# A change to a kernel

A Trainium2 kernel in Tile for eight cores. Each change is traced through the code before it is run; then its result is given, and at the end why.

## The reference

~~~python
import numpy as np
import jax
import jax.numpy as jnp
def _softmax(x, axis=-1):
    return jax.nn.softmax(x, axis=axis)
def _gelu(x):
    return jax.nn.gelu(x, approximate=True)
def _silu(x):
    return jax.nn.silu(x)
def _sigmoid(x):
    return jax.nn.sigmoid(x)
def _layernorm(x, axis=-1, eps=1e-05):
    m = jnp.mean(x, axis=axis, keepdims=True)
    v = jnp.var(x, axis=axis, keepdims=True)
    return (x - m) / jnp.sqrt(v + eps)
def _scatter_add(tgt, idx, src, axis=0):
    return tgt.at[idx].add(src)
def _segment_sum(src, seg, n):
    return jax.ops.segment_sum(src, seg, n)
kernel_name = 'mk_seq_postln_d1_jaxref_r8_bfee4a'
def setup_float32(seed: int=0):
    np.random.seed(seed)
    _w = jnp.asarray
    def _L0_attn_setup():
        import jax, jax.numpy as jnp
        import numpy as np
        B, L, D, H = (2, 256, 128, 16)
        C = D // H
        SCALE = 1.0 / np.sqrt(D).astype(np.float32)
        key = jax.random.key(0)
        ks = jax.random.split(key, 5)
        return {'x': jax.random.normal(ks[0], (B, L, D), dtype=jnp.float32), 'w_qkv': jax.random.normal(ks[1], (3 * D, D), dtype=jnp.float32) * (1.0 / np.sqrt(D)), 'b_qkv': jax.random.normal(ks[2], (3 * D,), dtype=jnp.float32) * 0.02, 'w_o': jax.random.normal(ks[3], (D, D), dtype=jnp.float32) * (1.0 / np.sqrt(D)), 'b_o': jax.random.normal(ks[4], (D,), dtype=jnp.float32) * 0.02}
    _L0_attn_in = _L0_attn_setup()
    def _L0_ffn_setup():
        import jax, jax.numpy as jnp
        import numpy as np
        NUM_EXPERTS = 8
        N_EMBD = 128
        D_FF = 4 * N_EMBD
        B, S = (4, 256)
        key = jax.random.key(0)
        ks = jax.random.split(key, 6)
        x = jax.random.normal(ks[0], (B, S, N_EMBD), dtype=jnp.float32)
        gate_w = jax.random.normal(ks[1], (N_EMBD, NUM_EXPERTS), dtype=jnp.float32) * 0.02
        w1 = jax.random.normal(ks[2], (NUM_EXPERTS, N_EMBD, D_FF), dtype=jnp.float32) * 0.02
        b1 = jnp.zeros((NUM_EXPERTS, D_FF), dtype=jnp.float32)
        w2 = jax.random.normal(ks[3], (NUM_EXPERTS, D_FF, N_EMBD), dtype=jnp.float32) * 0.02
        b2 = jnp.zeros((NUM_EXPERTS, N_EMBD), dtype=jnp.float32)
        return {'x': x, 'gate_w': gate_w, 'w1': w1, 'b1': b1, 'w2': w2, 'b2': b2}
    _L0_ffn_in = _L0_ffn_setup()
    _d = {'L0_attn_x': _L0_attn_in['x'], 'L0_attn_w_qkv': _L0_attn_in['w_qkv'], 'L0_attn_b_qkv': _L0_attn_in['b_qkv'], 'L0_attn_w_o': _L0_attn_in['w_o'], 'L0_attn_b_o': _L0_attn_in['b_o'], 'L0_ffn_gate_w': _L0_ffn_in['gate_w'], 'L0_ffn_w1': _L0_ffn_in['w1'], 'L0_ffn_b1': _L0_ffn_in['b1'], 'L0_ffn_w2': _L0_ffn_in['w2'], 'L0_ffn_b2': _L0_ffn_in['b2']}
    _x0 = _d['L0_attn_x']
    _d['L0_attn_x'] = jax.random.normal(jax.random.fold_in(jax.random.key(0), 1), (8, 512, 128), dtype=_x0.dtype)
    del _x0
    return _d
def reference_float32(L0_attn_x, L0_attn_w_qkv, L0_attn_b_qkv, L0_attn_w_o, L0_attn_b_o, L0_ffn_gate_w, L0_ffn_w1, L0_ffn_b1, L0_ffn_w2, L0_ffn_b2):
    def _L0_attn_ref(x, w_qkv, b_qkv, w_o, b_o):
        import jax, jax.numpy as jnp
        import numpy as np
        B, L, D, H = (2, 256, 128, 16)
        C = D // H
        SCALE = 1.0 / np.sqrt(D).astype(np.float32)
        b, l, d = x.shape
        h, c = (H, d // H)
        qkv = jnp.einsum('bld,ed->ble', x, w_qkv) + b_qkv
        q, k, v = jnp.split(qkv, 3, axis=-1)
        q = q.reshape(b, l, h, c)
        k = k.reshape(b, l, h, c)
        v = v.reshape(b, l, h, c)
        attn = jax.nn.softmax(jnp.einsum('blhc,bmhc->bhlm', q, k) * SCALE, axis=-1)
        heads = jnp.einsum('bhlm,bmhc->blhc', attn, v).reshape(b, l, d)
        return jnp.einsum('bld,ed->ble', heads, w_o) + b_o + x
    def _L0_ffn_ref(x, gate_w, w1, b1, w2, b2):
        import jax, jax.numpy as jnp
        import numpy as np
        NUM_EXPERTS = 8
        N_EMBD = 128
        D_FF = 4 * N_EMBD
        B, S = (4, 256)
        Bb, Ss, D = x.shape
        x_flat = x.reshape(-1, D)
        router_logits = x_flat @ gate_w
        router_probs = jax.nn.softmax(router_logits, axis=-1)
        expert_idx = jnp.argmax(router_probs, axis=-1)
        expert_w = jnp.take_along_axis(router_probs, expert_idx[:, None], axis=1)[:, 0]
        out = jnp.zeros_like(x_flat)
        for e in range(NUM_EXPERTS):
            h = jax.nn.gelu(x_flat @ w1[e] + b1[e], approximate=False)
            y = h @ w2[e] + b2[e]
            sel = expert_idx == e
            out = out + jnp.where(sel, expert_w, 0.0)[:, None] * y
        return out.reshape(Bb, Ss, D)
    x = L0_attn_x
    x = _layernorm(x + _L0_attn_ref(x, L0_attn_w_qkv, L0_attn_b_qkv, L0_attn_w_o, L0_attn_b_o), axis=-1)
    x = _layernorm(x + _L0_ffn_ref(x, L0_ffn_gate_w, L0_ffn_w1, L0_ffn_b1, L0_ffn_w2, L0_ffn_b2), axis=-1)
    return x
_drawn_inputs = setup_float32
def setup_float32(seed=0):
    import zlib
    import numpy as np
    out = dict(_drawn_inputs(seed))
    spreads = {'L0_ffn_b1': (0.0, 0.8), 'L0_ffn_b2': (0.0, 0.477)}
    factors = {'L0_attn_b_qkv': 4.89,
     'L0_attn_b_o': 5.421,
     'L0_ffn_gate_w': 3.068,
     'L0_ffn_w1': 6.179,
     'L0_ffn_w2': 5.617}
    for name, (base, spread) in spreads.items():
        noise = np.random.default_rng([zlib.crc32(name.encode()), seed]).standard_normal(out[name].shape)
        drawn = base * np.exp(spread * noise) if base else spread * noise
        out[name] = jnp.asarray(drawn.astype(out[name].dtype))
    for name, factor in factors.items():
        out[name] = (out[name] * factor).astype(out[name].dtype)
    return out
def setup_inputs():
    return {k: jnp.asarray(v).astype(jnp.bfloat16) for k, v in setup_float32(0).items()}
def reference(**inputs):
    out = reference_float32(**{k: v.astype(jnp.float32) for k, v in inputs.items()})
    return jax.tree.map(lambda v: v.astype(jnp.bfloat16), out)
~~~

## The kernel

This version passes the check below.

~~~python
import numpy as np
import concourse.bass as bass
import concourse.tile as tile
from concourse import mybir
from concourse.libnrt import get_dma_mask_from_physical, PhysicalAddress, ArmIdentity
BF = mybir.dt.bfloat16
F16 = mybir.dt.float16
F32 = mybir.dt.float32
I32 = mybir.dt.int32
U32 = mybir.dt.uint32
AF = mybir.ActivationFunctionType
OP = mybir.AluOpType
AX = mybir.AxisListType
ET = mybir.EngineType
SCALE = float(1.0 / np.sqrt(128.0))
EPS = 1e-5
CAP = 96
NS = 3
CAPB = 64
SAFE = 36.0
def input_shard_spec():
    return {"L0_attn_x": (("core_a", "core_b", "hbm"), None, None)}
def phys_of(arm, logical):
    for k in range(128):
        a = ArmIdentity(arm.node_id_4 * 128 + k, n=512 if arm.node_id_4 else 128)
        if a.logical == logical:
            return k
    raise AssertionError
def kernel(tc, ins, outs):
    nc = tc.nc
    out = outs[0]
    x = ins["L0_attn_x"]
    wqkv, bqkv = ins["L0_attn_w_qkv"], ins["L0_attn_b_qkv"]
    wo, bo = ins["L0_attn_w_o"], ins["L0_attn_b_o"]
    gw, w1, b1, w2, b2 = (ins["L0_ffn_" + k] for k in ("gate_w", "w1", "b1", "w2", "b2"))
    ar = np.arange(128)
    cf = np.zeros((128, 3 * 128 + 4 + 8 + 8 + 8 + 4), np.float32)
    cf[:, 0:128] = np.eye(128)
    cf[:, 128:256] = ar[:, None] < ar[None, :]
    cf[:, 256:384] = (ar[:, None] // 8) == (ar[None, :] // 8)
    for i in range(4):
        cf[:, 384 + i] = ((ar // 8) % 4 == i)
    for e in range(8):
        cf[:, 388 + e] = ar + CAP * e
        cf[0, 396 + e] = CAP * e
        cf[0, 404 + e] = CAPB * e
    for b in range(4):
        cf[:, 412 + b] = ar + 128 * b
    cf_d = nc.inline_tensor(cf, name="constf")
    from contextlib import ExitStack
    with ExitStack() as st:
        P1 = st.enter_context(tc.tile_pool(name="p1", bufs=1))
        PW = st.enter_context(tc.tile_pool(name="pw", bufs=3))
        PP = st.enter_context(tc.tile_pool(name="pp", bufs=8))
        psS = st.enter_context(tc.tile_pool(name="psS", bufs=2, space=bass.MemoryType.PSUM))
        psN = st.enter_context(tc.tile_pool(name="psN", bufs=2, space=bass.MemoryType.PSUM))
        psM = st.enter_context(tc.tile_pool(name="psM", bufs=2, space=bass.MemoryType.PSUM))
        nc.scalar.preload_act_table_set("natural_log_exp_and_others")
        def T(shape, dt, name):
            return P1.tile(shape, dt, name=name)
        x_sb = T([128, 4, 128], BF, "x_sb")
        nc.sync.dma_start(out=x_sb[:], in_=x[0].rearrange("(p t) d -> p t d", p=128))
        wq_sb = T([128, 3, 128], BF, "wq_sb")
        nc.scalar.dma_start(out=wq_sb[:], in_=wqkv[:, :].rearrange("(t p) d -> p t d", p=128))
        bq_sb = T([128, 3], BF, "bq_sb")
        nc.sync.dma_start(out=bq_sb[:], in_=bqkv[:].rearrange("(t p) -> p t", p=128))
        cst = T([128, 416], F32, "cst")
        nc.sync.dma_start(out=cst[:], in_=cf_d[:, :])
        wo_sb = T([128, 128], BF, "wo_sb")
        nc.sync.dma_start(out=wo_sb[:], in_=wo[:, :])
        gw_sb = T([128, 8], BF, "gw_sb")
        nc.sync.dma_start(out=gw_sb[:], in_=gw[:, :])
        bo_sb = T([128, 1], BF, "bo_sb")
        nc.sync.dma_start(out=bo_sb[:], in_=bo[:].rearrange("(e o) -> e o", o=1))
        w1_sb = T([128, 8, 512], BF, "w1_sb")
        w10 = T([128, 8, 512], BF, "w10")
        nc.sync.dma_start(out=w1_sb[:], in_=w1[:, :, :].rearrange("e p f -> p e f"))
        nc.sync.dma_start(out=w10[:], in_=w1[:, 0:1, :].rearrange("e o f -> o e f").broadcast_to([128, 8, 512]))
        w1p = T([128, 8, 512], BF, "w1p")
        w2_sb = T([128, 8, 4, 128], BF, "w2_sb")
        b2_sb = T([8, 128], BF, "b2_sb")
        b2B = T([128, 4, 128], BF, "b2B")
        ysb = T([128, 8, 128], BF, "ysb")
        iof = T([128, 128], F32, "iof")
        idb = T([128, 128], BF, "idb")
        z32 = T([128, 512], BF, "z32")
        onz = T([128, 4, 32], BF, "onz")
        vz = T([128, 4, 4, 128], BF, "vz")
        mhalf = T([128, 3], F32, "mhalf")
        ebase = T([128, 8], F32, "ebase")
        onesb = T([128, 128], BF, "onesb")
        ones16 = T([128, 128], F16, "ones16")
        onesA = T([128, 128], F16, "onesA")
        eid = T([128, NS, 128], F16, "eid")
        onr = T([128, 128], BF, "onr")
        iota8 = T([128, 8], U32, "iota8")
        iosl = T([128, 8 * CAP], F16, "iosl")
        sid = T([128, 8, 128], F16, "sid")
        sidB = T([128, 4, 128], F16, "sidB")
        posB = T([128, 128], F16, "posB")
        lands = [T([128, 8, 2, 128], BF, f"land{k}") for k in range(2)]
        bqf = T([128, 3], F32, "bqf")
        bm0 = T([128, 1], F32, "bm0")
        def transp(dst, srcs, copy, pool=None, tag="m"):
            ps = (pool or psM).tile([128, 512], BF, name="ps_t", tag=tag)
            for n, s in enumerate(srcs):
                nc.tensor.transpose(ps[:, n * 128:(n + 1) * 128], s, idb[:])
            copy(dst, ps[:, 0:128 * len(srcs)])
        x1b = T([128, 5, 128], BF, "x1b")
        xT = T([128, 512], BF, "xT")
        wT = T([128, 384], BF, "wT")
        qT = T([128, 512], BF, "qT")
        kT = T([128, 512], BF, "kT")
        kTm = T([128, 4, 512], BF, "kTm")
        with tc.manual_schedule(engines={ET.Activation, ET.PE, ET.DVE, ET.Pool}):
            nc.gpsimd.iota(iof[:], pattern=[[1, 128]], base=0, channel_multiplier=-1, allow_small_or_imprecise_dtypes=True)
            nc.vector.memset(z32[:], 0.0)
            nc.vector.tensor_scalar(idb[:], iof[:], 0.0, None, op0=OP.is_equal)
            warm = psS.tile([128, 2, 512], F32, name="S")
            def warm_up(n, w):
                for _ in range(n):
                    nc.tensor.matmul(warm[:, 0, 0:w], lhsT=z32[:, 0:128], rhs=z32[:, 0:w], start=True, stop=True)
            warm_up(4, 512)
            nc.gpsimd.memset(vz[:].rearrange("p a b c -> p (a b c)").bitcast(U32), 0)
            nc.gpsimd.tensor_copy(bqf[:], bq_sb[:])
            nc.vector.memset(onz[:], 0.0)
            for i in range(4):
                nc.vector.memset(onz[:, i, 8 * i:8 * i + 8], 1.0)
            nc.vector.memset(mhalf[:], -0.5)
            nc.vector.memset(ebase[:], float(np.e))
            nc.vector.memset(onesb[:], 1.0)
            nc.vector.memset(ones16[:], 1.0)
            nc.vector.memset(x1b[:, :, 0:1], 1.0)
            nc.vector.memset(onr[:], 0.0)
            nc.vector.memset(onesA[:], 1.0)
            nc.vector.memset(onesA[:, CAP:CAP + 1], 0.0)
            nc.vector.memset(eid[:], 0.0)
            nc.vector.memset(onr[0:1, :], 1.0)
            nc.vector.memset(onr[32:33, :], 1.0)
            nc.gpsimd.tensor_tensor(bm0[:], bqf[:, 1:2], cst[:, 384:385], op=OP.mult)
            transp(xT[:], [x_sb[:, t, :] for t in range(4)], nc.vector.tensor_copy, psN, "nd")
            warm_up(1, 256)
            transp(wT[:, 128:256], [wq_sb[:, 1, :]], nc.scalar.copy)
            transp(wT[:, 0:128], [wq_sb[:, 0, :]], nc.scalar.copy, psN, "nd")
            warm_up(2, 256)
            psk = [psM.tile([128, 256], F32, name="ps_k0", tag="m") for _ in range(2)]
            for h in range(2):
                nc.tensor.matmul(psk[h][:], lhsT=wT[:, 128:256], rhs=xT[:, 256 * h:256 * h + 256], start=True, stop=True)
            psq = psN.tile([128, 512], F32, name="ps_q", tag="nd")
            nc.tensor.matmul(psq[:], lhsT=wT[:, 0:128], rhs=xT[:], start=True, stop=True)
            warm_up(4, 256)
            nc.vector.tensor_scalar(kTm[:, 0, 0:256], psk[0][:], bqf[:, 1:2], cst[:, 384:385], op0=OP.add, op1=OP.mult)
            nc.scalar.activation(kTm[:, 0, 256:512], psk[1][:], AF.Identity, bias=bm0[:], scale=cst[:, 384:385])
            nc.scalar.activation(qT[:, 0:128], psq[:, 0:128], AF.Identity, bias=bqf[:, 0:1])
            for h in range(2):
                nc.vector.tensor_scalar(kT[:, 256 * h:256 * h + 256], psk[h][:], bqf[:, 1:2], None, op0=OP.add)
            transp(wT[:, 256:384], [wq_sb[:, 2, :]], nc.vector.tensor_copy, psN, "nd")
        nc.sync.dma_start(out=w2_sb[:], in_=w2[:, :, :].rearrange("e (c p) d -> p e c d", p=128))
        nc.sync.dma_start(out=b2_sb[:], in_=b2[:, :])
        nc.sync.dma_start(out=ysb[CAP:CAP + 1], in_=b2[:, :].rearrange("(o e) d -> o e d", o=1))
        for k in range(2):
            nc.sync.dma_start(out=b2B[64 * k:64 * k + 64],
                              in_=b2[:, :].rearrange("(o e k) d -> o e k d", o=1, k=2)[:, :, k].broadcast_to([64, 4, 128]))
        def keep_warm(nd, n, first=False):
            for k in range(n):
                nc.tensor.matmul(nd[:, 256:512], lhsT=z32[:, 0:128], rhs=z32[:, 0:256], start=first, stop=first,
                                 skip_group_check=True)
        def v_proj():
            psv = psM.tile([128, 512], F32, name="ps_v", tag="m")
            for mc in range(4):
                sl = slice(mc * 128, (mc + 1) * 128)
                nc.tensor.matmul(psv[:, sl], lhsT=xT[:, sl], rhs=wT[:, 256:384], start=True, stop=True)
            nc.vector.tensor_scalar(kTm[:, 1, :], kT[:], cst[:, 385:386], None, op0=OP.mult)
            for i in range(4):
                src = psv[:].rearrange("p (m j c) -> p m j c", m=4, j=4)[:, :, :, 8 * i:8 * i + 8]
                dst = vz[:, i].rearrange("p m (j c) -> p m j c", j=4)[:, :, :, 8 * i:8 * i + 8]
                nc.vector.tensor_copy(dst, src)
                if i < 2:
                    nc.vector.tensor_scalar(kTm[:, i + 2, :], kT[:], cst[:, 386 + i:387 + i], None, op0=OP.mult)
            nc.vector.tensor_scalar(qT[:, 128:512], psq[:, 128:512], bqf[:, 0:1], None, op0=OP.add)
        WG = T([128, 136], BF, "WG")
        WGl = T([128, 8], BF, "WGl")
        XG = T([128, 136], BF, "XG")
        brow = T([128, 136], BF, "brow")
        gwf = T([128, 8], F32, "gwf")
        gwh = T([128, 8], BF, "gwh")
        gwl = T([128, 8], BF, "gwl")
        XGl = T([128, 8], BF, "XGl")
        trib = T([128, 128], BF, "trib")
        blkb = T([128, 128], BF, "blkb")
        id16 = T([128, 128], F16, "id16")
        baser = T([128, 2, 8], BF, "baser")
        flag = T([128, 1], I32, "flag")
        fb = T([128, 1], F32, "fb")
        sq = T([128, 2, 512], BF, "sq")
        mm = T([128, 2], F32, "mm")
        bd = T([128, 1], F32, "bd")
        def pool_w1(es):
            for e in es:
                nc.gpsimd.tensor_tensor(w1p[:, e, :], w1_sb[:, e, :], w10[:, e, :], op=OP.subtract)
        def pool_a():
            nc.gpsimd.memset(brow[:], 0.0)
            nc.gpsimd.tensor_scalar(XG[:, 0:128], cst[:, 0:128], 2.0, None, op0=OP.mult)
            nc.gpsimd.iota(iota8[:], pattern=[[1, 8]], base=0, channel_multiplier=0, allow_small_or_imprecise_dtypes=True)
            nc.gpsimd.iota(iosl[:], pattern=[[1, 8 * CAP]], base=0, channel_multiplier=0, allow_small_or_imprecise_dtypes=True)
            nc.gpsimd.iota(sid[:], pattern=[[CAP, 8], [0, 128]], base=0, channel_multiplier=1, allow_small_or_imprecise_dtypes=True)
            nc.gpsimd.iota(sid[CAP:CAP + 1], pattern=[[1, 8], [0, 128]], base=0, channel_multiplier=0, allow_small_or_imprecise_dtypes=True)
            nc.gpsimd.iota(sidB[:], pattern=[[128, 4], [0, 128]], base=0, channel_multiplier=1, allow_small_or_imprecise_dtypes=True)
            nc.gpsimd.tensor_copy(trib[:], cst[:, 128:256])
            nc.gpsimd.tensor_copy(baser[:].rearrange("p a b -> p (a b)"), cst[:, 396:412])
            nc.gpsimd.tensor_copy(id16[:], cst[:, 0:128])
            nc.gpsimd.tensor_copy(blkb[:], cst[:, 256:384])
            nc.gpsimd.tensor_tensor(sq[:, 0, :], qT[:], qT[:], op=OP.mult)
            nc.gpsimd.tensor_tensor(sq[:, 1, :], kT[:], kT[:], op=OP.mult)
            pool_w1(range(5))
        def pool_b():
            pool_w1(range(5, 8))
            nc.sync.dma_start(out=w1p[0:1], in_=b1[:, :].rearrange("(o e) f -> o e f", o=1))
        def pool_c():
            for ld in lands:
                nc.gpsimd.memset(ld[:].rearrange("p a b c -> p (a b c)").bitcast(U32), 0)
        def derived_a():
            transp(WG[:, 0:128], [wo_sb[:]], nc.vector.tensor_copy)
            psg = psM.tile([128, 8], F32, name="ps_gm", tag="m")
            nc.tensor.matmul(psg[:], lhsT=onesb[:], rhs=gw_sb[:], start=True, stop=True)
            nc.vector.scalar_tensor_tensor(gwf[:], psg[:], -1.0 / 128, gw_sb[:], op0=OP.mult, op1=OP.add)
            nc.vector.tensor_copy(gwh[:], gwf[:])
            nc.vector.tensor_tensor(gwl[:], gwf[:], gwh[:], op=OP.subtract)
            nc.vector.tensor_scalar(XG[:, 128:136], gwh[:], 2.0, None, op0=OP.mult)
            nc.vector.tensor_scalar(XGl[:], gwl[:], 2.0, None, op0=OP.mult)
        def derived_b():
            psg = psM.tile([128, 8], F32, name="ps_wg", tag="m")
            nc.tensor.matmul(psg[:], lhsT=wo_sb[:], rhs=gwh[:], start=True, stop=False)
            nc.tensor.matmul(psg[:], lhsT=wo_sb[:], rhs=gwl[:], start=False, stop=True)
            nc.vector.tensor_copy(WG[:, 128:136], psg[:])
            nc.vector.tensor_tensor(WGl[:], psg[:], WG[:, 128:136], op=OP.subtract)
        def derived_c():
            psb = psM.tile([1, 136], F32, name="ps_br", tag="m")
            kw = dict(skip_group_check=True)
            nc.tensor.matmul(psb[:, 0:128], lhsT=bo_sb[:], rhs=idb[:], start=True, stop=False, **kw)
            nc.tensor.matmul(psb[:, 128:136], lhsT=bo_sb[:], rhs=gwh[:], start=False, stop=False, **kw)
            nc.tensor.matmul(psb[:, 128:136], lhsT=bo_sb[:], rhs=gwl[:], start=False, stop=False, **kw)
            nc.tensor.matmul(psb[:, 128:136], lhsT=bq_sb[:, 2:3], rhs=WGl[:], start=False, stop=False, **kw)
            nc.tensor.matmul(psb[:], lhsT=bq_sb[:, 2:3], rhs=WG[:], start=False, stop=True, **kw)
            nc.vector.tensor_copy(brow[0:1, :], psb[:])
            nc.vector.tensor_tensor(brow[32:33, :], psb[:], brow[0:1, :], op=OP.subtract)
        def guard(n):
            ps = psM.tile([128, 512], F32, name="ps_bd", tag="m")
            nc.tensor.matmul(ps[:], lhsT=blkb[:], rhs=sq[:, n, :], start=True, stop=True)
            nc.vector.tensor_reduce(mm[:, n:n + 1], ps[:], axis=AX.X, op=OP.max)
            if n == 1:
                nc.vector.tensor_tensor(bd[:], mm[:, 0:1], mm[:, 1:2], op=OP.mult)
        def guard_diag():
            db = T([128, 128], BF, "db")
            nc.vector.tensor_scalar(db[:], idb[:], bd[:], None, op0=OP.mult)
            return db
        def guard_flag(db):
            ps2 = psM.tile([128, 128], F32, name="ps_bd2", tag="m")
            nc.tensor.matmul(ps2[:], lhsT=onesb[:], rhs=db[:], start=True, stop=True)
            bm = T([128, 1], F32, "bm")
            nc.vector.tensor_reduce(bm[:], ps2[:], axis=AX.X, op=OP.max)
            nc.vector.tensor_scalar(fb[:], bm[:], (SAFE / SCALE) ** 2, None, op0=OP.is_gt)
        headsT = T([128, 512], BF, "headsT")
        x1 = T([128, 5, 128], F32, "x1")
        pw_ = T([128, 5], F32, "pw_")
        oh = T([128, 5, 8], BF, "oh")
        yos = [T([128, 2, 128], BF, f"yo{k}") for k in range(2)]
        yf = T([128, 4, 128], BF, "yf")
        perm = T([128, NS, 8 * CAP], BF, "perm")
        posT = T([128, NS * 128], F16, "posT")
        permB = T([128, 512], BF, "permB")
        permTB = T([128, 4, 128], BF, "permTB")
        xsB = T([128, 512], BF, "xsB")
        ysB = T([128, 4, 128], BF, "ysB")
        def qk(u):
            c, i, jp = u // 8, (u // 2) % 4, u % 2
            S = psS.tile([128, 2, 512], F32, name="S")
            for mc in range(4):
                for hh in range(2):
                    r = slice(32 * (2 * jp + hh), 32 * (2 * jp + hh) + 32)
                    nc.tensor.matmul(S[:, hh, mc * 128:(mc + 1) * 128], lhsT=kTm[r, i, mc * 128:(mc + 1) * 128],
                                     rhs=qT[r, c * 128:(c + 1) * 128], start=True, stop=True,
                                     tile_position=(32 * (2 * jp + hh), 0))
            pt = PP.tile([128, 2, 512], BF, name="pt")
            nc.scalar.activation(pt[:], S[:], AF.Exp, scale=SCALE)
            return pt
        def av(nd, i, pts):
            kw = dict(skip_group_check=True)
            for mc in range(4):
                for dn in range(2):
                    for j in range(4):
                        r = slice(32 * j, 32 * j + 32)
                        nc.tensor.matmul(nd[r, dn * 128:(dn + 1) * 128],
                                         lhsT=onz[:, i, :] if dn else vz[:, i, mc, r],
                                         rhs=pts[j // 2][:, j % 2, mc * 128:(mc + 1) * 128],
                                         start=(i == 0 and mc == 0 and dn == 0), stop=(i == 3 and mc == 3),
                                         tile_position=(0, 32 * j), **kw)
        def norm_rc(nd):
            rc = PW.tile([128, 128], F32, name="rc")
            nc.vector.reciprocal(rc[:], nd[:, 128:256])
            return rc
        def norm_mul(t, nd, rc):
            nc.vector.tensor_tensor(headsT[:, t * 128:(t + 1) * 128], nd[:, 0:128], rc[:], op=OP.mult)
        def z_x(t, pz, xt=None):
            xt = xT[:, t * 128:(t + 1) * 128] if xt is None else xt
            kw = dict(skip_group_check=True)
            nc.tensor.matmul(pz[:], lhsT=xt, rhs=XG[:], start=True, stop=False, **kw)
            nc.tensor.matmul(pz[:, 128:136], lhsT=xt, rhs=XGl[:], start=False, stop=False, **kw)
            nc.tensor.matmul(pz[:], lhsT=onr[:], rhs=brow[:], start=False, stop=False, **kw)
        def z_h(t, pz, ht=None):
            ht = headsT[:, t * 128:(t + 1) * 128] if ht is None else ht
            kw = dict(skip_group_check=True)
            nc.tensor.matmul(pz[:, 128:136], lhsT=ht, rhs=WGl[:], start=False, stop=False, **kw)
            nc.tensor.matmul(pz[:], lhsT=ht, rhs=WG[:], start=False, stop=True, **kw)
        def z_mm(t, xt=None, ht=None):
            pz = psM.tile([128, 136], F32, name="ps_z", tag="m")
            z_x(t, pz, xt)
            z_h(t, pz, ht)
            return pz
        def ln_stats(src, mv=None, rs=None):
            bs = PW.tile([128, 6], F32, name="bs")
            nc.vector.bn_stats(bs[:], src)
            mv = PW.tile([128, 2], F32, name="mv") if mv is None else mv
            nc.vector.bn_aggr(mv[:], bs[:])
            ve = PW.tile([128, 1], F32, name="ve")
            nc.vector.tensor_scalar(ve[:], mv[:, 1:2], EPS, None, op0=OP.add)
            rs = PW.tile([128, 1], F32, name="rs") if rs is None else rs
            nc.gpsimd.tensor_tensor(rs[:], ve[:], mhalf[:, 0:1], op=OP.pow)
            return mv, rs
        def onehot(t, pz):
            L = pz[:, 128:136]
            mx = PW.tile([128, 8], F32, name="mx")
            nc.vector.max(mx[:], L)
            yield
            ix = PW.tile([128, 8], U32, name="ix")
            nc.vector.max_index(ix[:], mx[:], L)
            yield
            nc.vector.tensor_tensor(oh[:, t, :], iota8[:], ix[:, 0:1].broadcast_to([128, 8]), op=OP.is_equal)
            if t < NS:
                nc.vector.tensor_copy(eid[:, t, CAP:CAP + 1], ix[:, 0:1])
            yield L, mx
        def x1_out(t, pz, mv, rs, which):
            dst, lo = (x1b, 1) if which == 0 else (x1, 0)
            nc.vector.tensor_scalar(dst[:, t, lo:128], pz[:, lo:128], mv[:, 0:1], rs[:], op0=OP.subtract, op1=OP.mult)
        def prob_pow(L, mx, rs):
            Ls = PW.tile([128, 8], F32, name="Ls")
            nc.vector.tensor_scalar(Ls[:], L, mx[:, 0:1], rs[:], op0=OP.subtract, op1=OP.mult)
            ex = PW.tile([128, 8], F32, name="ex")
            nc.gpsimd.tensor_tensor(ex[:], ebase[:], Ls[:], op=OP.pow)
            return ex
        def prob_red(ex):
            sm = PW.tile([128, 1], F32, name="sm")
            nc.vector.reduce_sum(sm[:], ex[:], axis=AX.X)
            return sm
        def prob_rcp(t, sm):
            nc.vector.reciprocal(pw_[:, t:t + 1], sm[:])
        def prob_sum(t, ex):
            prob_rcp(t, prob_red(ex))
        def stats_onehot(t, pz):
            o = onehot(t, pz)
            next(o)
            bs = PW.tile([128, 6], F32, name="bs")
            nc.vector.bn_stats(bs[:], pz[:, 0:128])
            next(o)
            mv = PW.tile([128, 2], F32, name="mv")
            nc.vector.bn_aggr(mv[:], bs[:])
            L, mx = next(o)
            ve = PW.tile([128, 1], F32, name="ve")
            nc.vector.tensor_scalar(ve[:], mv[:, 1:2], EPS, None, op0=OP.add)
            rs = PW.tile([128, 1], F32, name="rs")
            nc.gpsimd.tensor_tensor(rs[:], ve[:], mhalf[:, 0:1], op=OP.pow)
            return mv, rs, L, mx
        def post_dve(t, pz):
            mv, rs, L, mx = stats_onehot(t, pz)
            x1_out(t, pz, mv, rs, 0)
            x1_out(t, pz, mv, rs, 1)
            return prob_pow(L, mx, rs)
        def rank_mm(t):
            pk = psM.tile([128, 8], F32, name="ps_k", tag="m")
            nc.tensor.matmul(pk[:], lhsT=onr[:], rhs=baser[:, t // NS, :], start=True, stop=False)
            for tt in range(t % NS):
                nc.tensor.matmul(pk[:], lhsT=onesb[:], rhs=oh[:, tt, :], start=False, stop=False)
            nc.tensor.matmul(pk[:], lhsT=trib[:], rhs=oh[:, t, :], start=False, stop=True)
            return pk
        def rank_dve(t, pk, mid=None):
            jk = PW.tile([128, 8], F32, name="jk")
            pos = PW.tile([128, 1], F32, name="pos")
            nc.vector.scalar_tensor_tensor(jk[:], pk[:], 1.0, oh[:, t, :], op0=OP.mult, op1=OP.mult, accum_out=pos[:])
            if t < NS:
                nc.vector.tensor_scalar(perm[:, t, :], iosl[:], pos[:], None, op0=OP.is_equal)
            else:
                nc.vector.tensor_scalar(permB[:], iosl[:, 0:512], pos[:], None, op0=OP.is_equal)
                mid()
            dp = PW.tile([128, 128], F16, name="dp")
            nc.vector.tensor_scalar(dp[:], id16[:], pos[:], None, op0=OP.mult)
            return dp
        def pos_mm(t, dp, pp=None):
            if pp is None:
                pp = psM.tile([128, 144], F32, name="ps_p", tag="m")[:]
            nc.tensor.matmul(pp[:, 0:128], lhsT=(onesA if t < NS else ones16)[:], rhs=dp[:], start=True, stop=t >= NS)
            if t < NS:
                nc.tensor.matmul(pp[:, 0:128], lhsT=eid[:, t, :], rhs=id16[:], start=False, stop=True)
            return pp
        def pos_bc(t, pp):
            sl = slice(t * 128, (t + 1) * 128)
            nc.vector.tensor_copy(posT[:, sl], pp[:, 0:128])
        def build_permT(t, e0=0, e1=8):
            sl = slice(128 * t, 128 * t + 128)
            pb = posT[0:CAP + 1, sl].rearrange("p (o n) -> p o n", o=1).broadcast_to([CAP + 1, e1 - e0, 128])
            nc.vector.tensor_tensor(permT[0:CAP + 1, e0:e1, sl], pb, sid[0:CAP + 1, e0:e1], op=OP.is_equal)
        xs = T([128, 8 * CAP], BF, "xs")
        permT = T([128, 8, NS * 128], BF, "permT")
        H = 4 * CAP
        def gather_mm(h, ps, ts):
            for t in ts:
                nc.tensor.matmul(ps[:], lhsT=x1b[:, t, :], rhs=perm[:, t, h * H:(h + 1) * H],
                                 start=(t == 0), stop=(t == NS - 1))
        def gather_ev(h, ps, copy):
            copy(xs[:, h * H:(h + 1) * H], ps[:])
        def count_mm(ps):
            for t in range(4):
                o = 128 + 8 * (t // NS)
                nc.tensor.matmul(ps[:, o:o + 8], lhsT=onesb[:], rhs=oh[:, t, :], start=(t in (0, NS)), stop=(t in (NS - 1, 3)),
                                 skip_group_check=True)
        def overflow_dve(ps):
            cm = PW.tile([128, 2], F32, name="cm")
            nc.vector.tensor_reduce(cm[:], ps[:, 128:144].rearrange("p (a b) -> p a b", a=2), axis=AX.X, op=OP.max)
            fb2 = PW.tile([128, 1], F32, name="fb2")
            def over_a():
                nc.vector.tensor_scalar(fb2[:], cm[:, 0:1], float(CAP), fb[:], op0=OP.is_gt, op1=OP.max)
            def over_b():
                nc.vector.tensor_scalar(flag[:], cm[:, 1:2], float(CAPB), fb2[:], op0=OP.is_gt, op1=OP.max)
            return over_a, over_b
        def gather_b():
            ps = psM.tile([128, 512], F32, name="ps_g", tag="m")
            nc.tensor.matmul(ps[:], lhsT=x1b[:, 3, :], rhs=permB[:], start=True, stop=True)
            for k in range(2):
                sl = slice(256 * k, 256 * k + 256)
                nc.vector.tensor_copy(xsB[:, sl], ps[:, sl])
        def permT_b(pp, over):
            nc.vector.tensor_copy(posB[:], pp[:, 0:128])
            over[0]()
            pb = posB[:].rearrange("p (o n) -> p o n", o=1).broadcast_to([128, 4, 128])
            nc.vector.tensor_tensor(permTB[:], pb, sidB[:], op=OP.is_equal)
            over[1]()
        def ffn1_b(k):
            S = psS.tile([128, 2, 512], F32, name="S")
            for e in range(4):
                for c in range(4):
                    o = (e % 2) * 256 + c * 64
                    nc.tensor.matmul(S[:, e // 2, o:o + 64], lhsT=w1p[:, 4 * k + e, c * 128:(c + 1) * 128],
                                     rhs=xsB[:, (4 * k + e) * 64:(4 * k + e) * 64 + 64], start=True, stop=True)
            h = PP.tile([128, 2, 512], BF, name="pt")
            nc.scalar.activation(h[:], S[:], AF.Gelu)
            return h
        def ffn2_b_mm(ps, k, h):
            for e in range(4):
                q = 64 * (e % 2)
                for c in range(4):
                    o = (e % 2) * 256 + c * 64
                    nc.tensor.matmul(ps[q:q + 64, e // 2, :], lhsT=h[:, e // 2, o:o + 64],
                                     rhs=w2_sb[:, 4 * k + e, c, :], start=(c == 0), stop=(c == 3),
                                     tile_position=(0, q), skip_group_check=True)
        def ffn2_b_ev(ps, k):
            nc.scalar.copy(ysB[:, 2 * k:2 * k + 2, :], ps[:])
        def combine_b_mm(ps, rhs, first):
            for b in range(4):
                nc.tensor.matmul(ps, lhsT=permTB[:, b, :], rhs=rhs[:, b, :], start=(first and b == 0),
                                 stop=(not first and b == 3))
        hs = T([128, 8, 4, CAP], BF, "hs")
        def ffn1_sparse(e2):
            S = psS.tile([128, 2, 512], F32, name="S")
            for k in range(2):
                e = 2 * e2 + k
                for c in range(4):
                    nc.tensor.matmul(S[:, k, c * CAP:(c + 1) * CAP], lhsT=w1p[:, e, c * 128:(c + 1) * 128],
                                     rhs=xs[:, e * CAP:(e + 1) * CAP], start=True, stop=True)
            nc.scalar.activation(hs[:, 2 * e2:2 * e2 + 2].rearrange("p a b c -> p a (b c)"), S[:, :, 0:4 * CAP], AF.Gelu)
        def ffn2_sparse_mm(ps, e0, es):
            for e in es:
                for c in range(4):
                    nc.tensor.matmul(ps[0:CAP, e - e0, :], lhsT=hs[:, e, c, :], rhs=w2_sb[:, e, c, :],
                                     start=(c == 0), stop=(c == 3), skip_group_check=True)
        def ffn2_sparse_ev(ps, e0, n, copy):
            copy(ysb[0:CAP, e0:e0 + n, :], ps[0:CAP])
        def combine_mm(t, ps):
            for e in range(8):
                nc.tensor.matmul(ps, lhsT=permT[0:CAP + 1, e, t * 128:(t + 1) * 128], rhs=ysb[0:CAP + 1, e, :],
                                 start=(e == 0), stop=(e == 7))
            return ps
        accs = T([128, 4, 128], F32, "accs")
        mvs = T([128, 4, 2], F32, "mvs")
        rss = T([128, 4], F32, "rss")
        ves = T([128, 4], F32, "ves")
        def combine_acc(t, ps):
            nc.vector.scalar_tensor_tensor(accs[:, t, :], ps, pw_[:, t:t + 1], x1[:, t, :], op0=OP.mult, op1=OP.add)
        bss = [T([128, 6], F32, f"bs{t}") for t in range(4)]
        def ln_bn(t):
            nc.vector.bn_stats(bss[t][:], accs[:, t, :])
        def ln_ve(t0):
            for t in (t0, t0 + 1):
                nc.vector.bn_aggr(mvs[:, t, :], bss[t][:])
            nc.vector.tensor_scalar(ves[:, t0:t0 + 2], mvs[:, t0:t0 + 2, 1], EPS, None, op0=OP.add)
        def ln_pow(t0):
            nc.gpsimd.tensor_tensor(rss[:, t0:t0 + 2], ves[:, t0:t0 + 2], mhalf[:, 0:2], op=OP.pow)
        def final_out(t):
            nc.vector.tensor_scalar(yos[t // 2][:, t % 2, :], accs[:, t, :], mvs[:, t, 0:1], rss[:, t:t + 1],
                                    op0=OP.subtract, op1=OP.mult)
        nms = T([128, 4], F32, "nms")
        def final_nm(t):
            nc.vector.scalar_tensor_tensor(nms[:, t:t + 1], mvs[:, t, 0:1], -1.0, rss[:, t:t + 1], op0=OP.mult, op1=OP.mult)
        def final_act(t):
            nc.scalar.activation(yos[t // 2][:, t % 2, :], accs[:, t, :], AF.Identity, bias=nms[:, t:t + 1], scale=rss[:, t:t + 1])
        x1T = T([128, 128], BF, "x1T")
        def x1_transpose(t):
            ps = psM.tile([128, 128], BF, name="ps_xt", tag="m")
            nc.tensor.transpose(ps[:], x1b[:, t, :], idb[:])
            nc.vector.tensor_copy(x1T[:], ps[:])
        def ffn1_dense(e2):
            S = psS.tile([128, 2, 512], F32, name="S")
            for k in range(2):
                e = e2 * 2 + k
                for c in range(4):
                    nc.tensor.matmul(S[:, k, c * 128:(c + 1) * 128], lhsT=w1p[:, e, c * 128:(c + 1) * 128],
                                     rhs=x1T[:], start=True, stop=True)
            h = PP.tile([128, 2, 512], BF, name="pt")
            nc.scalar.activation(h[:], S[:], AF.Gelu)
            return h
        def dense_init(t):
            G = PW.tile([128, 8], F32, name="G")
            nc.vector.tensor_scalar(G[:], oh[:, t, :], pw_[:, t:t + 1], None, op0=OP.mult)
            psg = psM.tile([8, 128], F32, name="ps_gt", tag="m")
            nc.tensor.transpose(psg[:], G[:], cst[:, 0:128])
            GT = PW.tile([8, 128], BF, name="GT")
            nc.vector.tensor_copy(GT[:], psg[:])
            psb = psM.tile([128, 128], F32, name="ps_b", tag="m")
            nc.tensor.matmul(psb[:], lhsT=GT[:], rhs=b2_sb[:], start=True, stop=True)
            acc = PW.tile([128, 128], F32, name="acc_d")
            nc.vector.tensor_tensor(acc[:], psb[:], x1[:, t, :], op=OP.add)
            return G, acc
        def ffn2_dense_mm(e2, h):
            psy = psM.tile([128, 2, 128], F32, name="ps_y", tag="m")
            for k in range(2):
                for c in range(4):
                    nc.tensor.matmul(psy[:, k, :], lhsT=h[:, k, c * 128:(c + 1) * 128], rhs=w2_sb[:, 2 * e2 + k, c, :],
                                     start=(c == 0), stop=(c == 3))
            return psy
        def ffn2_dense_acc(e2, psy, G, acc):
            for k in range(2):
                e = 2 * e2 + k
                nc.vector.scalar_tensor_tensor(acc[:], psy[:, k, :], G[:, e:e + 1], acc[:], op0=OP.mult, op1=OP.add)
        def ffn2_dense(e2, h, G, acc):
            ffn2_dense_acc(e2, ffn2_dense_mm(e2, h), G, acc)
        def exact_tile(t):
            qf = T([128, 128], BF, "qf")
            nc.vector.tensor_copy(qf[:], qT[:, bass.ds(t * 128, 128)])
            xf = T([128, 128], BF, "xf")
            nc.vector.tensor_copy(xf[:], xT[:, bass.ds(t * 128, 128)])
            ph = psM.tile([128, 128], F32, name="ps_h", tag="m")
            for j in range(4):
                for i in range(4):
                    r = slice(32 * j, 32 * j + 32)
                    d0 = 32 * j + 8 * i
                    S = psS.tile([128, 2, 512], F32, name="S")
                    nc.tensor.matmul(S[:, 0, :], lhsT=qf[r, :], rhs=kTm[r, i, :], start=True, stop=True,
                                     tile_position=(32 * j, 0))
                    m = PW.tile([128, 1], F32, name="em")
                    nc.vector.reduce_max(m[:], S[:, 0, :], axis=AX.X)
                    nm = PW.tile([128, 1], F32, name="enm")
                    nc.vector.tensor_scalar(nm[:], m[:], -SCALE, None, op0=OP.mult)
                    pe = PP.tile([128, 2, 512], BF, name="pt")
                    dn = PW.tile([128, 1], F32, name="edn")
                    nc.scalar.activation(pe[:, 0, :], S[:, 0, :], AF.Exp, bias=nm[:], scale=SCALE, accum_out=dn[:])
                    rd = PW.tile([128, 1], F32, name="erd")
                    nc.vector.reciprocal(rd[:], dn[:])
                    nc.vector.tensor_scalar(pe[:, 0, :], pe[:, 0, :], rd[:], None, op0=OP.mult)
                    pst = psM.tile([128, 512], BF, name="ps_et", tag="m")
                    for mc in range(4):
                        nc.tensor.transpose(pst[:, mc * 128:(mc + 1) * 128], pe[:, 0, mc * 128:(mc + 1) * 128], idb[:])
                    nc.vector.tensor_copy(pe[:, 1, :], pst[:])
                    for mc in range(4):
                        nc.tensor.matmul(ph[:, d0:d0 + 8], lhsT=pe[:, 1, mc * 128:(mc + 1) * 128],
                                         rhs=vz[:, i, mc, d0:d0 + 8], start=(mc == 0), stop=(mc == 3))
            hb = PW.tile([128, 128], BF, name="hb")
            nc.vector.tensor_copy(hb[:], ph[:])
            hf = T([128, 128], BF, "hf")
            transp(hf[:], [hb[:]], nc.vector.tensor_copy)
            prob_sum(4, post_dve(4, z_mm(4, xf[:], hf[:])))
            x1_transpose(4)
            G, acc = dense_init(4)
            for e2 in range(4):
                ffn2_dense(e2, ffn1_dense(e2), G, acc)
            mv, rs = ln_stats(acc[:])
            yt = T([128, 128], BF, "yt")
            nc.vector.tensor_scalar(yt[:], acc[:], mv[:, 0:1], rs[:], op0=OP.subtract, op1=OP.mult)
            nc.vector.tensor_copy(yf[:, bass.ds(t, 1), :].rearrange("p o d -> p (o d)"), yt[:])
            nc.vector.tensor_copy(accs[:, bass.ds(t, 1), :].rearrange("p o d -> p (o d)"), acc[:])
            nc.vector.tensor_copy(mvs[:, bass.ds(t, 1), :].rearrange("p o d -> p (o d)"), mv[:])
            vt = PW.tile([128, 1], F32, name="vt")
            nc.vector.tensor_scalar(vt[:], mv[:, 1:2], EPS, None, op0=OP.add)
            nc.gpsimd.tensor_copy(ves[:, bass.ds(t, 1)], vt[:])
        def exact_all():
            with tc.For_i(0, 4, 1) as t:
                exact_tile(t)
            nc.gpsimd.tensor_copy(yos[0][:], yf[:, 0:2, :])
        with tc.manual_schedule(engines={ET.Activation, ET.PE, ET.DVE, ET.Pool}):
            nds, ex, dp = {}, {}, {}
            def new_nd(c):
                nds[c] = psN.tile([128, 512], F32, name="nd", tag="nd")
                return nds[c]
            pts = {0: qk(0), 1: qk(1)}
            v_proj()
            pool_a()
            keep_warm(new_nd(0), 6, True)
            def attn_qk(u):
                if u < 32:
                    pts[u] = qk(u)
            def attn_av(P):
                c, i = P // 4, P % 4
                av(nds[c], i, (pts.pop(2 * P), pts.pop(2 * P + 1)))
            warm_n = {0: 4, 3: 1, 4: 1, 5: 0, 7: 0, 8: 1, 12: 1, 13: 0, 14: 0}
            for P in range(15):
                c, i = P // 4 - 1, P % 4
                attn_qk(2 * P + 2)
                if i == 0 and P > 0:
                    new_nd(P // 4)
                if P == 2:
                    derived_b()
                if P == 3:
                    derived_c()
                if P in (5, 7):
                    guard((P - 5) // 2)
                if P == 9:
                    guard_flag(db)
                if c >= 0 and i == 2:
                    dp[c] = rank_dve(c, rank_mm(c))
                    if c < 2:
                        prob_sum(c, ex[c])
                if c >= 0 and i == 3:
                    pos_bc(c, pos_mm(c, dp[c]))
                if P == 13:
                    g0 = psN.tile([128, H], F32, name="ps_g0", tag="nd")
                    gather_mm(0, g0, (0, 1))
                keep_warm(nds[P // 4], warm_n.get(P, 2), i == 0)
                attn_qk(2 * P + 3)
                if P == 14:
                    build_permT(1)
                    g1 = psM.tile([128, H], F32, name="ps_g", tag="m")
                    gather_mm(1, g1, (0, 1))
                attn_av(P)
                if P == 0:
                    derived_a()
                if i == 3:
                    norm_mul(P // 4, nds[P // 4], norm_rc(nds[P // 4]))
                if c >= 0 and i == 0:
                    ex[c] = post_dve(c, z_mm(c))
                    if c == 0:
                        pool_b()
                    if c == 1:
                        pool_c()
                if P == 9:
                    build_permT(0)
                if P == 7:
                    db = guard_diag()
            nc.scalar.preload_act_table_set("gelu_and_others")
            gather_mm(0, g0, (2,))
            attn_av(15)
            gather_ev(0, g0, nc.vector.tensor_copy)
            prob_sum(2, ex[2])
            rc3 = norm_rc(nds[3])
            gather_mm(1, g1, (2,))
            gather_ev(1, g1, nc.scalar.copy)
            ffn1_sparse(0)
            pp2 = pos_mm(2, dp[2])
            norm_mul(3, nds[3], rc3)
            pos_bc(2, pp2)
            build_permT(2, 0, 4)
            pz = psN.tile([128, 136], F32, name="ps_z3", tag="nd")
            z_x(3, pz)
            ffn1_sparse(1)
            z_h(3, pz)
            mv, rs, L, mx = stats_onehot(3, pz)
            ys0 = psN.tile([128, 4, 128], F32, name="ps_ys", tag="nd")
            ffn1_sparse(2)
            ffn2_sparse_mm(ys0, 0, (0,))
            ffn1_sparse(3)
            dpB = rank_dve(3, rank_mm(3), lambda: x1_out(3, pz, mv, rs, 0))
            ffn2_sparse_mm(ys0, 0, (1, 2, 3))
            ffn2_sparse_ev(ys0, 0, 4, nc.scalar.copy)
            sy = psS.tile([128, 2, 512], F32, name="S")
            ys1 = sy[:, 0, 0:256].rearrange("p (a b) -> p a b", a=2)
            ffn2_sparse_mm(ys1, 4, (4,))
            ex3 = prob_pow(L, mx, rs)
            gather_b()
            ffn2_sparse_mm(ys1, 4, (5,))
            ffn2_sparse_ev(ys1, 4, 2, nc.scalar.copy)
            ys2 = psM.tile([128, 2, 128], F32, name="ps_ys", tag="m")
            ffn2_sparse_mm(ys2, 6, (6, 7))
            ffn2_sparse_ev(ys2, 6, 2, nc.scalar.copy)
            build_permT(2, 4, 8)
            pp = pos_mm(3, dpB, sy[:, 1, 0:144])
            count_mm(pp)
            permT_b(pp, overflow_dve(pp))
            hB = [ffn1_b(0)]
            x1_out(3, pz, mv, rs, 1)
            hB.append(ffn1_b(1))
            c0 = combine_mm(0, psM.tile([128, 128], F32, name="ps_c0", tag="m")[:])
            combine_acc(0, c0)
            sm = prob_red(ex3)
            c3 = psS.tile([128, 2, 512], F32, name="S")[:, 0, 0:128]
            y3a = psN.tile([128, 2, 128], F32, name="ps_y3a", tag="nd")
            c1 = combine_mm(1, psN.tile([128, 128], F32, name="ps_cb", tag="nd")[:])
            ln_bn(0)
            combine_acc(1, c1)
            prob_rcp(3, sm)
            combine_b_mm(c3, b2B, True)
            ffn2_b_mm(y3a, 0, hB[0])
            ffn2_b_ev(y3a, 0)
            y3b = psM.tile([128, 2, 128], F32, name="ps_y3", tag="m")
            ffn2_b_mm(y3b, 1, hB[1])
            ffn2_b_ev(y3b, 1)
            ln_bn(1)
            ln_ve(0)
            ln_pow(0)
            c2 = combine_mm(2, psN.tile([128, 128], F32, name="ps_cb", tag="nd")[:])
            combine_b_mm(c3, ysB, False)
            for t in (1, 0):
                final_nm(t)
                final_act(t)
            combine_acc(2, c2)
            combine_acc(3, c3)
            ln_bn(2)
            ln_bn(3)
            ln_ve(2)
            rv = nc.values_load(flag[0:1, 0:1], min_val=0, max_val=1, skip_runtime_bounds_check_because="0 or 1 by is_gt")
            with tc.If(rv > 0, preferred_fallthrough_block=False):
                exact_all()
        with tc.collective(replica_groups=[list(range(8))], shared_outs=[ld[:] for ld in lands], sems=2) as cc:
            def send(k):
                for arm in tc.SwitchCoreId([ET.Pool], n=128):
                    rank = arm.logical % 8
                    base = arm.logical - rank
                    root = phys_of(arm, base)
                    if rank != 0:
                        pa = PhysicalAddress.from_phys(root)
                        cc.remote_dma(lands[k][:, rank], yos[k][:], remote_sem=cc.sems[k], pid=pa.pnc, routing_id=pa.rid,
                                      dma_engine_mask=get_dma_mask_from_physical(int(arm) % 128, root))
                    elif k == 0:
                        cc.wait_entry_barrier(synchronizes=[ld[:] for ld in lands])
                    else:
                        inc = 0
                        for r in range(1, 8):
                            inc += bin(get_dma_mask_from_physical(phys_of(arm, base + r), int(arm) % 128)).count("1")
                        for j in range(2):
                            cc.wait_inc(cc.sems[j], inc, acquire=[lands[j][:]])
            send(0)
            with tc.manual_schedule(engines={ET.DVE, ET.Pool}):
                ln_pow(2)
                final_out(3)
                final_out(2)
            send(1)
        ov = out[:, :, :].rearrange("r (p t) d -> p r t d", p=128)
        nc.sync.dma_start(out=ov[:, 0, 0:2], in_=yos[0][:])
        nc.sync.dma_start(out=ov[:, 0, 2:4], in_=yos[1][:])
        nc.scalar.dma_start(out=ov[:, 1:8, 0:2], in_=lands[0][:, 1:8])
        nc.sync.dma_start(out=ov[:, 1:8, 2:4], in_=lands[1][:, 1:8])
~~~

## The check

Each version is built for the chip and then run in the instruction-level simulator with its race detector on. The run must end, and the outputs must be finite and agree with the reference within bounds. A version can fail by a data race, a semaphore race, a deadlock, NaN or inf, wrong values, a read of memory that it has not written, or a refusal by the build. The simulator fills memory that was never written with NaN and refuses most reads of bytes that still belong to an earlier tile. Tile gives a tile its slot at its first write; tiles of one tag take their slots in the order in which the code first writes them, while other ready work may be reordered; a deadlock over slots is found when the kernel is built.

## Change 1, to the kernel above

~~~diff
--- before.py
+++ after.py
@@ -618,7 +618,7 @@
             def attn_av(P):
                 c, i = P // 4, P % 4
                 av(nds[c], i, (pts.pop(2 * P), pts.pop(2 * P + 1)))
-            warm_n = {0: 4, 3: 1, 4: 1, 5: 0, 7: 0, 8: 1, 12: 1, 13: 0, 14: 0}
+            warm_n = {0: 4, 3: 1, 4: 0, 5: 1, 6: 2, 7: 1, 8: 0, 9: 1, 10: 2, 11: 1, 12: 0, 13: 1, 14: 0}
             for P in range(15):
                 c, i = P // 4 - 1, P % 4
                 attn_qk(2 * P + 2)
@@ -628,9 +628,9 @@
                     derived_b()
                 if P == 3:
                     derived_c()
-                if P in (5, 7):
-                    guard((P - 5) // 2)
-                if P == 9:
+                if P in (5, 9):
+                    guard((P - 5) // 4)
+                if P == 11:
                     guard_flag(db)
                 if c >= 0 and i == 2:
                     dp[c] = rank_dve(c, rank_mm(c))
@@ -641,7 +641,10 @@
                 if P == 13:
                     g0 = psN.tile([128, H], F32, name="ps_g0", tag="nd")
                     gather_mm(0, g0, (0, 1))
-                keep_warm(nds[P // 4], warm_n.get(P, 2), i == 0)
+                if c >= 0 and i == 0:
+                    pz = psM.tile([128, 136], F32, name="ps_z", tag="m")
+                    z_x(c, pz)
+                keep_warm(nds[P // 4], warm_n.get(P, 2), i == (1 if c >= 0 else 0))
                 attn_qk(2 * P + 3)
                 if P == 14:
                     build_permT(1)
@@ -653,14 +656,15 @@
                 if i == 3:
                     norm_mul(P // 4, nds[P // 4], norm_rc(nds[P // 4]))
                 if c >= 0 and i == 0:
-                    ex[c] = post_dve(c, z_mm(c))
+                    z_h(c, pz)
+                    ex[c] = post_dve(c, pz)
                     if c == 0:
                         pool_b()
                     if c == 1:
                         pool_c()
                 if P == 9:
                     build_permT(0)
-                if P == 7:
+                if P == 9:
                     db = guard_diag()
             nc.scalar.preload_act_table_set("gelu_and_others")
             gather_mm(0, g0, (2,))
~~~

### Trace

1. The hunks, in order.
 - `warm_n`: new counts of filler matmuls per trip. They write `nd[:, 256:512]`, in the PSUM bank of the `psN` tile with tag "nd".
 - Guard timing: `guard` now runs at P = 5 and 9 (argument 0 and 1), and `guard_flag(db)` at P = 11. These touch `psM` tag "m", `sq`, `mm`, `bd`, `db`, `fb`.
 - Before `keep_warm`, on trips with c >= 0 and i == 0, `pz` is taken from `psM` tag "m" and `z_x(c, pz)` fills it.
 - The third argument of `keep_warm` changes from `i == 0` to `i == (1 if c >= 0 else 0)`. This sets `start` and `stop` on the filler matmuls.
 - After `attn_av`, `z_mm(c)` becomes `z_h(c, pz)` plus `post_dve(c, pz)`.
 - `guard_diag` moves from the end of P = 7 to the end of P = 9.

2. Guard chain. Is a value read before it is made? P = 5 runs `guard(0)`, which writes `mm[:, 0:1]`. P = 9 runs `guard((9 - 5) // 4)` = `guard(1)`, which writes `mm[:, 1:2]` and, through `if n == 1`, writes `bd`. The end of P = 9 runs `db = guard_diag()`, which reads `bd`. P = 11 runs `guard_flag(db)`, so the Python name exists by then. `fb` is first read in `over_a`, after the loop. `sq` comes from `pool_a`, called before the loop. This closes.

3. `z_x` moved earlier. Does each operand exist? On P = 4 it reads `xT[:, 0:128]` (filled in the first block), `XG` (columns 0:128 from `pool_a`, 128:136 from `derived_a` at P = 0), `XGl` (P = 0), `onr`, and `brow` (zeroed in `pool_a`, rows 0 and 32 written by `derived_c` at P = 3). All are traced earlier under those names. `z_h` stays after `attn_av(4)` and reads `headsT[:, 0:128]`, written by `norm_mul(0, ...)` at the end of P = 3. Closed.

4. `psM` slots. Can holding `pz` across `attn_qk(2P+3)` and `attn_av(P)` starve tag "m" (`bufs=2`)? At P = 4, 8 and 12 the only lines between `z_x` and `z_h` are `keep_warm`, `attn_qk` and `attn_av`. Their PSUM is `nds[...]` (`psN`) and `S` (`psS`). The branches that take tag "m" are at P = 2, 3, 5, 9, 11, 14 and at i = 2 or 3, none of which is P = 4, 8 or 12. One slot is held and no second tile of the tag is asked for in between. There is no cycle.

5. The group in `pz`. `z_x` opens with `start=True` over all 136 columns and `z_h` ends with `stop=True`. Do the fillers or `av` between them disturb it? They write other banks: two banks for each of two `S` slots, two for `psN`, two for `psM`, eight in all. `first_mm` clears only the bank holding its output, as the Trainium skill's page "PSUM — Partial Sum Buffer" states. Closed for `pz`.

6. The `start` flag of the fillers. `keep_warm` issues `nc.tensor.matmul(nd[:, 256:512], ..., start=first, stop=first, skip_group_check=True)`. The tile `nd` is [128, 512] F32, 2048 bytes per partition, exactly one bank. `av` accumulates in columns 0:256 of that same bank, with `start=(i == 0 and mc == 0 and dn == 0)`, so it starts only on i = 0.
 The flag by trip:
 - P = 0: c = -1, so first = (i == 0) = True, n = 4. These come before `attn_av(0)`.
 - P = 1, 2, 3: first = False.
 - P = 4: c = 0, first = (0 == 1) = False, n = 0. No filler.
 - P = 5: c = 0, i = 1, first = True, n = `warm_n[5]` = 1. One filler with `start=True`.
 - P = 6, 7: False. P = 9: True with n = 1. P = 13: True with n = 1.

7. What lies in the bank at P = 5? `new_nd(1)` ran at P = 4 and `attn_av(4)` accumulated i = 0 there. In program order the P = 5 filler follows it, and `attn_av(5)` to `attn_av(7)` come after with `start=False`. The block is a `manual_schedule` that includes `ET.PE`, and the Trainium skill's "TensorE: Matmul & The Clock Gate" states that matmuls start and complete in program order.

8. Does a start on columns 256:512 reach columns 0:256? The PSUM page gives the zero region as the whole 2 KiB bank, whichever bytes the matmul writes, times the quadrants written. The filler has `z32[:, 0:128]` as `lhsT`, so M = 128 and all four quadrants are covered. It clears the bits of columns 0:256 and leaves the data. The kernel itself relies on this reach: `av` starts only with dn = 0 on columns 0:128, and the dn = 1 matmul on 128:256 must find its bits clear.

9. Next, `attn_av(5)` with i = 1, mc = 0. For each j the matmuls on `nd[r, 0:128]` and `nd[r, 128:256]` have `start=False` and find clear bits, so they overwrite. The i = 0 sums of the tile are gone. Might this leave merely wrong but finite numbers? The operands decide. `onz[:, i, :]` holds ones only in columns 8i to 8i+7, and `vz[:, i, mc, r]` is zero outside the same columns of each 32. With i = 1 the output rows 32j+0 to 32j+7 receive exact zeros, and i = 2 and 3 add zeros there. Those rows were the part that i = 0 alone supplied.

10. After P = 7, `norm_rc(nds[1])` computes `nc.vector.reciprocal(rc[:], nd[:, 128:256])`. In rows 32j to 32j+7 the denominator is exactly 0, giving inf. `norm_mul` then multiplies the numerator, also 0, by inf, which gives NaN in `headsT[:, 128:256]`. At P = 8 `z_h(1, pz)` contracts over all 128 partitions of `headsT`, so every logit and feature of token tile 1 is NaN. Tiles 2 and 3 follow through the starts at P = 9 and P = 13. Tile 0 is untouched.

11. Does anything mask it? `skip_group_check=True` is set on both `keep_warm` and `av`, so the group check is switched off for them. The guard in `fb` bounds only q and k norms, and the exact path in `exact_all` is taken only on `flag`. NaN would already have passed through `post_dve` before that branch. Nothing replaces `headsT` on the way.

12. Was a start at i = 1 needed to make columns 256:512 defined? With n = 0 on i = 0, the first filler at i = 1 finds bits already cleared by `av`'s starts in each quadrant, so an accumulating filler would have overwritten there. Nothing required the start.

13. Weighing. Steps 2 to 5 close, so the moved guard and split `z_x`/`z_h` are sound. Steps 6 to 10 hold on every schedule: the P = 5 filler clears the written bits of the i = 0 group. The zero rows of `onz` turn the loss into a zero denominator, so the first symptom is inf from the reciprocal and then NaN, ahead of any finite wrong value. The forecast is a failure by NaN or inf.

Verdict before the run: it produces NaN or inf (chance of passing: 3 in 100).

### Result

The version produced NaN or inf.

~~~text
concourse.bass_interp.WorkerFailure: Worker process crashed during simulation: 1 (exit code 1), 2 (exit code 1), 3 (exit code 1), 4 (exit code 1), 5 (exit code 1), 6 (exit code 1), 7 (exit code 1), 8 (exit code 1)
Worker 1 raised bass_rust.NonfiniteError: rc_857 has 4096 nonfinite elements, 25%
(The other workers' errors are in this exception's `raised`, and on stderr.)
~~~

## Trying a fix

Steps 6 to 10 found this. `rc_857` is an `rc` tile of `norm_rc`: its 4096 nonfinite elements, 25% of 128 by 128, are rows 32j to 32j+7 of step 10. No filler may start after i = 0.

~~~diff
--- before.py
+++ after.py
@@ -645,5 +645,5 @@
                     pz = psM.tile([128, 136], F32, name="ps_z", tag="m")
                     z_x(c, pz)
-                keep_warm(nds[P // 4], warm_n.get(P, 2), i == (1 if c >= 0 else 0))
+                keep_warm(nds[P // 4], warm_n.get(P, 2), i == 0)
                 attn_qk(2 * P + 3)
                 if P == 14:
~~~

At P = 5, 9 and 13 the fillers no longer start, so the i = 0 sums survive. P = 4, 8 and 12 issue none; `av` starts the bank in all four quadrants, so the first later filler finds clear bits in columns 256:512 and overwrites. The risk is the simulator's treatment of those unstarted columns, or a fault hidden behind the NaN in the split `pz` or moved guard. Both close on reading. Chance of passing: 93 in 100.

The patched version passed the check.

The pass confirms that the start at i = 1 was the fault and that the split `z_x`/`z_h`, the moved guard and the new `warm_n` counts hold together with the patch; none was run alone, and the patched version was not run on a chip. The patch cures the fault and gives up only the altered flag. A flag of `P == 0` at the same call would serve too, since `warm_n` is 0 at P = 4, 8 and 12.

## Why change 1 failed

The deciding rule comes from the PSUM skill page: a start clears the written bits, not the data, over the whole 2 KiB bank and every quadrant written.

Before the change the flag was `i == 0`, and those fillers came ahead of `av`'s i = 0 sums in program order, so their start had nothing of the group to clear.

On a chip the same sums would be lost, since the skill page measures this clearing on trn2 (this kernel not run there).

The trace in hindsight. Steps 8 to 10 decided it: the bank-wide clear, the overwrite by i = 1, then the zero denominator. The first symptom is in `rc`, as step 10 expected.

Step 4 is false in its list: "The branches that take tag "m" are at P = 2, 3, 5, 9, 11, 14 and at i = 2 or 3". `derived_a` at P = 0 also takes tag "m". The slot conclusion stands, since P = 0 is not a trip on which `pz` is held.

The patched version keeps the moved guard and the split `z_x`/`z_h`, so the closures in steps 2 to 5 agree with its pass. Its first filler on tiles 1 to 3 writes columns 256:512 without a start of its own, over clear bits, as step 12 argued it could.

To carry over. When a change moves or recomputes the `start` flag of a filler matmul, check which other columns of its PSUM bank hold an open accumulation at that point, because on trn2 the start clears the written bits of the whole bank in each quadrant it writes.
